# A change to a kernel

A Trainium2 kernel in raw Bass. Each change is traced through the code before it is run; then its result is given, and at the end why.

## The inputs

From the reference program:

~~~python
kernel_name = 'mk_adaln_ffn_d2_seqx_r8_2a28cb'
~~~

The reference program's inputs, by name, type and shape:

~~~text
x: float32 [8, 128, 128]
cond_1024: float32 [8, 128]
L0_cond_W_in: float32 [128, 128]
L0_cond_b_in: float32 [128]
L0_cond_Wih0: float32 [384, 128]
L0_cond_Whh0: float32 [384, 128]
L0_cond_bih0: float32 [384]
L0_cond_bhh0: float32 [384]
L0_cond_Wih1: float32 [384, 128]
L0_cond_Whh1: float32 [384, 128]
L0_cond_bih1: float32 [384]
L0_cond_bhh1: float32 [384]
L0_cond_W_out: float32 [128, 128]
L0_cond_b_out: float32 [128]
L0_cond_W_gate: float32 [128, 128]
L0_cond_b_gate: float32 [128]
L0_ffn_W_router: float32 [8, 128]
L0_ffn_W_gate: float32 [8, 512, 128]
L0_ffn_W_up: float32 [8, 512, 128]
L0_ffn_W_down: float32 [8, 128, 512]
L1_cond_base_layer: float32 [128, 128]
L1_cond_w1: float32 [128, 128]
L1_cond_b1: float32 [128]
L1_cond_w2: float32 [128, 2048]
L1_cond_b2: float32 [2048]
L1_cond_ln_g: float32 [128]
L1_cond_ln_b: float32 [128]
L1_ffn_w1: float32 [512, 128]
L1_ffn_b1: float32 [512]
L1_ffn_w2: float32 [128, 512]
L1_ffn_b2: float32 [128]
~~~

## The kernel

This version passes the check below. Parts that the changes do not touch are left out, as marked.

~~~python
from contextlib import ExitStack
import concourse.bass as bass
from concourse import mybir
ALU = mybir.AluOpType
ACT = mybir.ActivationFunctionType
F32 = mybir.dt.float32
F16 = mybir.dt.float16
BF16 = mybir.dt.bfloat16
AX_X = mybir.AxisListType.X
B = 8
T = 128
D = 128
E = 8
F = 512
FB = F // D
R = 8
STEPS = 16
TOK = STEPS * B
CHUNKS = T // STEPS
N = T * B
LAG = 5
GROUP = 4
SLOTS = T + LAG
START = 6
PIECE = 256
W_SCALE = 2.0 ** 12
H_SCALE = 2.0 ** 14
GRU_UNSCALE = 1.0 / (W_SCALE * H_SCALE)
EW_SCALE = 2.0 ** 10
O_SCALE = 2.0 ** 8
MOE_UNSCALE = 1.0 / (EW_SCALE * O_SCALE)
ROUND = 1.5 * 2.0 ** 23
EPS = 1e-5
MIN_RANGE = 1e-6
QP = 127.0
assert LAG == GROUP + 1
PAD = (GROUP + 1) * B
V_BIN, V_BGATE, V_BOUT, V_LNG, V_LNB, V_CB1, V_B1, V_CB2 = 0, 1, 2, 3, 4, 5, 6, 10
VECS = 26
R_, Z_, N_ = 0, 1, 2
IH, HH = 0, 1
def wait_count(eng, semaphore, count):
    if not isinstance(count, int) or count > 0:
        eng.wait_ge(semaphore, count)
def expert_of(c, s):
    k = (s - START) % 16
    return (c - 1 if s >= START else c - 2), k // 2, k % 2
def experts_before(c, s, n):
    chunk, e, _ = expert_of(c, s)
    return (chunk, e - n) if e >= n else (chunk - 1, e - n + E)
def is_chunk(c):
    return not isinstance(c, int) or 0 <= c < CHUNKS
def has_l1(c, s):
    return not isinstance(c, int) or 0 <= c * STEPS + s - LAG < T
def active(c, s):
    return 0 if is_chunk(c) else 1, 2 if has_l1(c, s) else 1
def has_step(c, s):
    return is_chunk(c) or has_l1(c, s)
def place(s):
    return (s - 1) // GROUP % 2, (s - 1) % GROUP
def by_gate(weights):
    return weights[:, :, :].rearrange("p k (g d) -> p k g d", g=3)
def misc_before(c):
    return CHUNKS + (3 * c - 4 if c > 1 else 0) if isinstance(c, int) else c * 3 + (CHUNKS + 2 - 6)
def pieces_of(c, s):
    k = c * STEPS + s - 4
    return range(2 * k, 2 * k + 2) if 0 <= k < E * 2 * F // PIECE // 2 else ()
COND_PE = {-1: (0, 1), 9: (2,), 10: (3,), 11: (4,), 12: (5,), 14: (6,), 16: (7,), 17: (8,)}
COND_DVE = {-1: (0, 1, 2), 13: (3,), 15: (4,), 17: (5,), 18: (6, 7), 19: (8,)}
GELU_TILES = [(f, slice(0, 2)) for f in range(FB - 1)] + [(FB - 1, slice(0, 1)), (FB - 1, slice(1, 2))]
QUARTERS = (0, 1, 2, 3)
QUANT_DVE = {0: 0, 2: 1, 3: 2, 4: 3, 5: 4, 6: 5}
def build(nc, xT, x_tok, first, gru0, gru1, proj, gate_up, down, cond_rows, biases, cond_w2, ffn, out):
    with ExitStack() as ctx:
        def sb(name, shape, dt=F32):
            return ctx.enter_context(nc.sbuf_tensor(name, shape, dt))
        def sem(name):
            return ctx.enter_context(nc.semaphore(name))
        first_sb = sb("first_sb", [D, 2 * D + B + VECS])
        w_in = first_sb[:, 0:D]
        condT = first_sb[:, D:D + B]
        c_w1 = first_sb[:, D + B + VECS:]
        def vec(k, n=1):
            return first_sb[:, D + B + k:D + B + k + n]
        xT_sb = sb("xT_sb", [D, N])
        x1_tok = sb("x1_tok", [D, CHUNKS, D])
# ... lines 87 to 90 left out
        gu_f = sb("gu_f", [D, E, 2 * F])
# ... lines 92 to 97 left out
        ones_f = sb("ones_f", [1, D])
        ident = sb("ident", [D, D])
        batch_mask = sb("batch_mask", [B * R, B])
        expert_no = sb("expert_no", [D, E])
        expert_no_i = sb("expert_no_i", [D, E], mybir.dt.int32)
        pow_half = sb("pow_half", [B, 1])
        warm = sb("warm", [D, 1])
        gru_hi = [sb(f"gru_hi{i}", [D, 2, 3 * D], F16) for i in range(2)]
        gru_lo = [sb(f"gru_lo{i}", [D, 2, 3 * D], F16) for i in range(2)]
        bias_f = sb("bias_f", [D, 4 * D])
        bias_hi = sb("bias_hi", [D, 4 * D], F16)
        bias_parts = sb("bias_parts", [D, 4 * D], F16)
        bias_on = sb("bias_on", [D, 2, GROUP * B], F16)
        mix = sb("mix", [D, 2, TOK])
        mix_hi = sb("mix_hi", [D, N + PAD], F16)
        mix_lo = sb("mix_lo", [D, N + PAD], F16)
        factors = sb("factors", [D, 2, 2, 24])
        addends = sb("addends", [D, 2, 24])
        z_gate = sb("z_gate", [D, 2, B])
        state = sb("state", [D, 2, 2, 24])
        parts = sb("parts", [D, 2 * GROUP, 2, 24], F16)
        gated = sb("gated", [D, STEPS, B])
        cond_gate = sb("cond_gate", [D, B])
        gain = sb("gain", [D, B])
        gu_hi = sb("gu_hi", [D, E, 2 * F], F16)
        gu_lo = sb("gu_lo", [D, E, 2 * F], F16)
        oT = sb("oT", [D, TOK])
# ... lines 125 to 167 left out
        q_step = sb("q_step", [D, 2])
        q_inv = sb("q_inv", [D, 2])
        out_step = sb("out_step", [D, 2])
        gelu_bias = sb("gelu_bias", [D, FB])
        b2_step = sb("b2_step", [D, D])
        x1_b2 = sb("x1_b2", [D, CHUNKS, D])
        o_sb = sb("o_sb", [D, CHUNKS, D])
        p_rz = ctx.enter_context(nc.psum_tensor("p_rz", [D, 2, 512], F32))
        p_n = ctx.enter_context(nc.psum_tensor("p_n", [D, 2, 512], F32))
        rz_at = p_rz[:, :, 0:32 * GROUP].rearrange("p k (t g l b) -> p k t g l b", g=2, l=2, b=B)
        n_at = p_n[:, :, 0:48 * GROUP].rearrange("p k (t l b a) -> p k t l b a", l=2, b=B, a=3)
        PRE = 48 * GROUP
        p_gu = ctx.enter_context(nc.psum_tensor("p_gu", [D, 2, 512], F32))
        p_ym = ctx.enter_context(nc.psum_tensor("p_ym", [D, 2, 512], F32))
        p_gate, p_up, p_y, p_misc = p_gu[:, 0, :], p_gu[:, 1, :], p_ym[:, 0, :], p_ym[:, 1, :]
        ffn1_banks = [p_rz, p_n, p_ym, p_gu]
        ffn2_banks = [p_rz[:, 0, :], p_rz[:, 1, :], p_n[:, 0, :], p_n[:, 1, :]]
        got = {k: sem(f"got_{k}") for k in
               ("first", "x0", "x", "gru0", "gru1", "proj", "cond", "c_w2", "ffn", "x_tok", "bias", "down")}
        got_gu = [sem(f"got_gu{e}") for e in range(E)]
        bias_cleared = sem("bias_cleared")
        const_ready = sem("const_ready")
        iota_ready = sem("iota_ready")
        split_hi = sem("split_hi")
        split_lo = sem("split_lo")
# ... lines 193 to 198 left out
        misc_taken = sem("misc_taken")
# ... lines 200 to 202 left out
        rz_ready = sem("rz_ready")
        nsum_ready = sem("nsum_ready")
        gates_ready = sem("gates_ready")
        z_ready = sem("z_ready")
        pre_ready = sem("pre_ready")
        kept_ready = sem("kept_ready")
        cand_ready = sem("cand_ready")
# ... lines 210 to 217 left out
        router_step = sem("router_step")
# ... lines 219 to 221 left out
        gu_lo_ready = sem("gu_lo_ready")
# ... lines 223 to 263 left out
        def _(sp):
# ... lines 265 to 268 left out
            for p in (0, D // 2):
                sp.dma_start(bias_raw[p:p + 33:32, :, :], biases).then_inc(got["bias"], 16)
            sp.dma_start(xT_sb[:, 0:TOK], xT[:, 0:TOK]).then_inc(got["x0"], 16)
            sp.dma_start(xT_sb[:, TOK:N], xT[:, TOK:N]).then_inc(got["x"], 16)
            sp.dma_start(gru_f[1][:, :, :], gru1).then_inc(got["gru1"], 16)
            sp.dma_start(proj_sb[:, :], proj).then_inc(got["proj"], 16)
            sp.dma_start(c_w2[:, :, :], cond_w2).then_inc(got["c_w2"], 16)
            for e in range(2):
                sp.dma_start(gu_f[:, e, :], gate_up[:, e, :]).then_inc(got_gu[e], 16)
            sp.dma_start(ffn_sb[:, :], ffn).then_inc(got["ffn"], 16)
            for e in range(2, E):
                sp.dma_start(gu_f[:, e, :], gate_up[:, e, :]).then_inc(got_gu[e], 16)
            sp.dma_start(down_f[:, :, :, :], down).then_inc(got["down"], 16)
            sp.dma_start(x1_tok[:, :, :], x_tok).then_inc(got["x_tok"], 16)
# ... lines 283 to 288 left out
        def _(pe):
            def prefill(layer_no, s, slots, moving_hi, moving_lo, first):
                bank_no, at = place(s)
                hi, lo, on = gru_hi[layer_no], gru_lo[layer_no], bias_on[:, layer_no, 0:slots * B]
                for g in (R_, Z_, N_):
                    if g == N_:
                        dst = n_at[:, bank_no, at:at + slots, layer_no, :, 2]
                    else:
                        dst = rz_at[:, bank_no, at:at + slots, g, layer_no, :]
                    pe.matmul(dst, bias_parts[:, g * D:(g + 1) * D], on,
                              start=first and g in (R_, N_), stop=False, skip_group_check=True)
                    w = slice(g * D, (g + 1) * D)
                    pe.matmul(dst, hi[:, IH, w], moving_hi, start=False, stop=False, skip_group_check=True)
                    pe.matmul(dst, lo[:, IH, w], moving_hi, start=False, stop=False, skip_group_check=True)
                    pe.matmul(dst, hi[:, IH, w], moving_lo, start=False, stop=False, skip_group_check=True)
                pe.matmul(n_at[:, bank_no, at:at + slots, layer_no, :, 0], bias_parts[:, 3 * D:4 * D],
                          on, start=False, stop=False, skip_group_check=True)
            def input0(c, s, slots):
                at = bass.ds(c * TOK + s * B, slots * B)
                prefill(0, s, slots, mix_hi[:, at], mix_lo[:, at], True)
            def input1(c, s):
                k = c * STEPS + s
                if isinstance(c, int) and k == LAG:
                    pe.wait_ge(split_lo, 2)
                pe.wait_ge(lo_ready, k - 1)
                ring = (s - LAG) % (2 * GROUP)
                h = parts[:, ring:ring + GROUP, 0, :]
                prefill(1, s, GROUP, h[:, :, 2:24:3], h[:, :, 1:24:3], False)
            def step(c, s):
                k, ring = c * STEPS + s, (s - 1) % (2 * GROUP)
                bank_no, at = place(s)
                layers = range(*active(c, s))
                wait_count(pe, hi_ready, k)
                for i in layers:
                    h_hi = parts[:, ring, i, 2:24:3]
                    for g in (R_, Z_):
                        for w in (gru_hi[i], gru_lo[i]):
                            pe.matmul(rz_at[:, bank_no, at, g, i, :], w[:, HH, g * D:(g + 1) * D], h_hi,
                                      start=False, stop=False, skip_group_check=True)
                    pe.matmul(n_at[:, bank_no, at, i, :, 0], gru_lo[i][:, HH, 2 * D:3 * D], h_hi,
                              start=False, stop=False, skip_group_check=True)
                wait_count(pe, lo_ready, k)
                for i in layers:
                    for g in (R_, Z_):
                        last = pe.matmul(rz_at[:, bank_no, at, g, i, :],
                                         gru_hi[i][:, HH, g * D:(g + 1) * D], parts[:, ring, i, 1:24:3],
                                         start=False, stop=False, skip_group_check=True)
                last.then_inc(rz_ready, 1)
                for i in layers:
                    both = parts[:, ring, i, :].rearrange("p (b k) -> p b k", k=3)[:, :, 1:3]
                    last = pe.matmul(n_at[:, bank_no, at, i, :, 0:2], gru_hi[i][:, HH, 2 * D:3 * D], both,
                                     start=False, stop=False, skip_group_check=True)
                last.then_inc(nsum_ready, 1)
            def mixed(k):
                wait_count(pe, misc_taken, k)
                pe.matmul(p_misc[:, 0:TOK], w_in, xT_sb[:, k * TOK:(k + 1) * TOK], start=True, stop=False)
                pe.matmul(p_misc[:, 0:TOK].rearrange("p (t b) -> p t b", b=B), ident[:, :],
                          condT.rearrange("p (a b) -> p a b", a=1).to_broadcast([D, STEPS, B]),
                          start=False, stop=True).then_inc(misc_written, 1)
            def expert_products(which, c, s):
                chunk, e, _ = expert_of(c, s)
                if not is_chunk(chunk):
                    return
                bank_, ready = (p_gate, gate_ready) if which == 0 else (p_up, up_ready)
                j = chunk * E + e
                x_hi, x_lo = o_hi[:, bass.ds(chunk * TOK, TOK)], o_lo[:, bass.ds(chunk * TOK, TOK)]
                if which == 0:
                    if e == 0:
                        pe.wait_ge(o_lo_ready, chunk + 1)
                    if isinstance(chunk, int) and chunk == 0:
                        pe.wait_ge(gu_lo_ready, 4 * (e + 1))
                    wait_count(pe, gate_read, j)
                else:
                    wait_count(pe, hidden_ready, j)
                for f, product in ((n // 3, n % 3) for n in range(3 * FB)):
                    w = slice(which * F + f * D, which * F + (f + 1) * D)
                    last = pe.matmul(bank_[:, f * D:(f + 1) * D], (gu_hi, gu_lo, gu_hi)[product][:, e, w],
                                     (x_hi, x_hi, x_lo)[product], start=product == 0, stop=product == 2)
                last.then_inc(ready, 1)
            def down_proj(c, s, before, blocks):
                chunk, e = experts_before(c, s, before)
                if is_chunk(chunk):
                    j = chunk * E + e
                    if blocks[0] == 0:
# ... lines 373 to 381 left out
            def cond_step(n):
                if n == 0:
                    pe.wait_ge(c_dve, 7)
                    pe.transpose(p_gate[:, 0:B], ln_x[:, :], ident[0:B, 0:B]).then_inc(c_pe, 1)
                elif n == 1:
                    pe.wait_ge(c_dve, 8)
                    pe.matmul(p_gate[:, 0:B], c_w1, ae[:, :], start=True, stop=True).then_inc(c_pe, 1)
                elif n < 6:
                    if n == 2:
# ... lines 391 to 403 left out
                else:
                    half = n - 7
                    pe.wait_ge(c_pool, 2)
                    for b in range(4):
                        last = pe.matmul((p_gate, p_up)[half][:, b * D:(b + 1) * D], ab_T[:, 0:D],
                                         b_T[:, 4 * half + b, :], start=True, stop=True)
                    last.then_inc(c_pe, 1)
            def slot(c, s):
                if has_l1(c, s) and s % GROUP == LAG % GROUP:
                    input1(c, s)
                if has_step(c, s):
                    step(c, s)
                if is_chunk(c) and s % GROUP == GROUP - 1:
                    if isinstance(c, int) and s == STEPS - LAG:
                        pe.wait_ge(mix_ready, 2 if c == 0 else CHUNKS)
                    input0(c, s + 2, GROUP)
                if isinstance(c, int) and c == 0:
                    if s == 1:
                        pe.wait_ge(got["x"], 16)
                    if s == 2:
                        pe.wait_ge(got["proj"], 16)
                        pe.matmul(p_y[:, 0:B], w_gate, condT, start=True, stop=True).then_inc(gate_done, 1)
                    if 1 <= s < CHUNKS:
                        mixed(s)
                if s == LAG and is_chunk(c - 1):
                    pe.wait_ge(gated_ready, c * STEPS)
                    pe.wait_ge(misc_taken, misc_before(c))
                    pe.matmul(p_misc[:, 0:TOK], w_out, gated[:, :, :].rearrange("p t b -> p (t b)"),
                              start=True, stop=True).then_inc(o_projected, 1)
                if s == START and is_chunk(c - 1):
                    pe.wait_ge(misc_taken, misc_before(c) + 1)
                    pe.matmul(p_misc[:, 0:E], oT[:, :], w_router, start=True, stop=True)\
                        .then_inc(logits_ready, 1)
                if s == START + 5 and is_chunk(c - 2):
                    pe.wait_ge(acc_ready, (c - 1) * E)
                    pe.wait_ge(misc_taken, misc_before(c) + (2 if is_chunk(c - 1) else 0))
                    pe.transpose(p_misc[:, 0:D], acc[:, 1, :], ident[:, :]).then_inc(x1_transposed, 1)
                if expert_of(c, s)[2] == 0:
                    expert_products(0, c, s)
                    down_proj(c, s, 2, (0, 1, 2))
                else:
                    down_proj(c, s, 2, (3,))
                    expert_products(1, c, s)
                if isinstance(c, int) and c < 2:
                    for n in COND_PE.get(c * STEPS + s, ()):
                        cond_step(n)
            pe.wait_ge(iota_ready, 1)
            for n in COND_PE[-1]:
                cond_step(n)
            pe.wait_ge(got["first"], 16)
            pe.wait_ge(got["x0"], 16)
            mixed(0)
            pe.wait_ge(init_done, 1)
            pe.wait_ge(split_lo, 1)
            pe.wait_ge(bias_step, 5)
            pe.wait_ge(mix_ready, 1)
            input0(0, 0, 1)
            input0(0, 1, GROUP)
            for s in range(16):
                slot(0, s)
            for s in range(16):
                slot(1, s)
            with pe.Fori(2, CHUNKS) as c:
                for s in range(16):
                    slot(c, s)
            for s in range(16):
                slot(CHUNKS, s)
            for s in range(START + 6):
                slot(CHUNKS + 1, s)
            pe.wait_ge(misc_taken, misc_before(CHUNKS + 1) + 1)
            pe.wait_ge(c_dve, 16)
            for b in range(B):
# ... lines 476 to 479 left out
            def all_max(k):
                pe.wait_ge(part_max_ready, k + 1)
                pe.transpose(p_y[0:1, 0:D], part_top[:, k:k + 1], ident[:, :]).then_inc(max_turned, 1)
                pe.wait_ge(row_max_ready, k + 1)
                pe.matmul(p_y[:, 256:257], ones_f[:, :], row_top[:, k:k + 1], start=True, stop=True)\
                    .then_inc(max_spread, 1)
# ... lines 486 to 507 left out
        def _(act):
            def gru(c, s):
                k, (bank_no, at) = c * STEPS + s, place(s)
                l0, l1 = active(c, s)
                act.wait_ge(rz_ready, k + 1)
                act.activation(factors[:, :, l0:l1, 2:24:3], rz_at[:, bank_no, at, :, l0:l1, :],
                               ACT.Sigmoid, scale=GRU_UNSCALE).then_inc(gates_ready, 1)
                wait_count(act, kept_ready, k)
                act.activation(z_gate[:, l0:l1, :], rz_at[:, bank_no, at, Z_, l0:l1, :],
                               ACT.Sigmoid, scale=-GRU_UNSCALE).then_inc(z_ready, 1)
                act.wait_ge(pre_ready, k + 1)
                act.activation(addends[:, l0:l1, 0:24:3],
                               p_n[:, bank_no, PRE + 24 * l0 + 2:PRE + 24 * l1:3], ACT.Tanh,
                               scale=GRU_UNSCALE).then_inc(cand_ready, 1)
            def mixed(k):
                act.wait_ge(misc_written, k + 1)
                wait_count(act, mix_ready, k - 1)
                act.activation(mix[:, k % 2, :], p_misc[:, 0:TOK], ACT.Tanh, bias=vec(V_BIN)).then_inc(misc_taken, 1)
                act.wait_ge(misc_taken, k + 1)
                act.activation(mix_hi[:, k * TOK:(k + 1) * TOK], mix[:, k % 2, :], ACT.Copy,
                               scale=H_SCALE).then_inc(mix_hi_ready, 1)
            def split_weights(layer_no):
                for gates, sign in ((slice(0, 3, 2), 1.0), (slice(1, 2), -1.0)):
                    last = act.activation(by_gate(gru_hi[layer_no])[:, :, gates, :],
                                          by_gate(gru_f[layer_no])[:, :, gates, :], ACT.Copy,
                                          scale=sign * W_SCALE)
                last.then_inc(split_hi, 1)
            def split_expert(piece):
                e, q = piece // 4, piece % 4
                if q == 0:
                    act.wait_ge(got_gu[e], 16)
                act.activation(gu_hi[:, e, q * 256:(q + 1) * 256], gu_f[:, e, q * 256:(q + 1) * 256], ACT.Copy,
                               scale=EW_SCALE).then_inc(gu_hi_ready, 1)
            def out_of_gate(c, s):
                chunk, e, part = expert_of(c, s)
                if is_chunk(chunk):
                    j = chunk * E + e
                    if part == 0:
                        act.wait_ge(gate_ready, j + 1)
                        wait_count(act, silu_ready, j)
                        act.activation(sig[:, :], p_gate[:, :], ACT.Sigmoid, scale=MOE_UNSCALE)
                    else:
                        act.activation(gate_c[:, :], p_gate[:, :], ACT.Copy, scale=MOE_UNSCALE)\
                            .then_inc(gate_read, 1)
            def slot(c, s):
                if has_step(c, s):
                    gru(c, s)
                if s == LAG and is_chunk(c - 1):
                    act.wait_ge(o_projected, c)
                    if not (isinstance(c, int) and c == 1):
                        act.wait_ge(logits_ready, c - 1)
                        act.wait_ge(o_lo_ready, c - 1)
                    act.activation(oT[:, :], p_misc[:, 0:TOK], ACT.Identity, bias=vec(V_BOUT))\
                        .then_inc(misc_taken, 1)
                    act.wait_ge(misc_taken, misc_before(c) + 1)
                    act.activation(o_hi[:, bass.ds((c - 1) * TOK, TOK)], oT[:, :], ACT.Copy, scale=O_SCALE)\
                        .then_inc(o_hi_ready, 1)
                out_of_gate(c, s)
                if s == START + 3 and is_chunk(c - 1):
                    act.wait_ge(gap_ready, c)
                    act.activation(top_w[:, 0:1], top_gap[:, :], ACT.Sigmoid, scale=-1.0)
                    act.activation(top_w[:, 1:2], top_gap[:, :], ACT.Sigmoid).then_inc(top_w_ready, 1)
                if s == START + 5 and is_chunk(c - 2):
                    act.wait_ge(x1_transposed, c - 1)
                    act.activation(x1T[:, bass.ds((c - 2) * TOK, TOK)], p_misc[:, 0:TOK], ACT.Copy)\
                        .then_inc(misc_taken, 1)
                if isinstance(c, int) and c < 2:
                    if c == 0 and 2 <= s <= CHUNKS:
                        mixed(s - 1)
                    if c == 0 and s == 1:
                        act.wait_ge(got["gru1"], 16)
                        split_weights(1)
                    if c == 0 and s == 3:
                        act.wait_ge(gate_done, 1)
                        act.activation(cond_gate[:, :], p_y[:, 0:B], ACT.Sigmoid, bias=vec(V_BGATE))\
                            .then_inc(gain_ready, 1)
                    for piece in pieces_of(c, s):
                        split_expert(piece)
# ... lines 586 to 588 left out
            act.wait_ge(c_pe, 2)
            act.activation(ch[:, :], p_gate[:, 0:B], ACT.Gelu, bias=vec(V_CB1)).then_inc(c_act, 1)
            act.wait_ge(got["gru0"], 16)
            split_weights(0)
# ... lines 593 to 611 left out
            for k, (f, halves) in enumerate(GELU_TILES):
                act.wait_ge(ffn1_ready, 2 * f + halves.stop)
                act.activation(ffn_h[:, f, halves.start * F:halves.stop * F].rearrange("p (h n) -> p h n", n=F),
                               ffn1_banks[f][:, halves, :], ACT.Gelu,
                               scale=out_step[:, 0:1], bias=gelu_bias[:, f:f + 1]).then_inc(gelu_ready, 1)
            act.wait_ge(step_ready, 3)
            for k, q in enumerate((2, 3)):
                at = slice(q * N // 4, (q + 1) * N // 4)
                act.activation(q_round[:, :, at], ffn_h[:, :, at], ACT.Copy,
                               scale=q_inv[:, 1:2], bias=ROUND).then_inc(h_rounded_act, 1)
            act.wait_ge(h_rounded_act, 2)
            act.activation(ffn_q[:, :, at], q_round[:, :, at], ACT.Copy, bias=-ROUND).then_inc(q_ready_act, 1)
        @block.vector
        def _(dve):
            def gru(c, s, between):
                k, buf, ring, (bank_no, at) = c * STEPS + s, s % 2, s % (2 * GROUP), place(s)
                l0, l1 = active(c, s)
                def flat(x):
                    return x[:, l0:l1, :].rearrange("p l k -> p (l k)")
                dve.wait_ge(gates_ready, k + 1)
                dve.wait_ge(nsum_ready, k + 1)
                dve.tensor_tensor_scan(p_n[:, bank_no, PRE + 24 * l0:PRE + 24 * l1], flat(factors[:, 0, :, :]),
                                       p_n[:, bank_no, 48 * at + 24 * l0:48 * at + 24 * l1],
                                       0.0, ALU.mult, ALU.add).then_inc(pre_ready, 1)
                dve.wait_ge(z_ready, k + 1)
                dve.tensor_tensor(addends[:, l0:l1, 2:24:3], z_gate[:, l0:l1, :],
                                  state[:, buf, l0:l1, 2:24:3], ALU.mult).then_inc(kept_ready, 1)
                between()
                dve.wait_ge(kept_ready, k + 1)
                dve.wait_ge(cand_ready, k + 1)
                dve.tensor_tensor_scan(flat(parts[:, ring, :, :]), flat(factors[:, 1, :, :]),
                                       flat(addends[:, :, :]), 0.0, ALU.mult, ALU.add).then_inc(hi_ready, 1)
                if has_l1(c, s):
                    wait_count(dve, gated_ready, k - LAG - 1)
                dve.tensor_tensor_scan(flat(state[:, 1 - buf, :, :]), flat(factors[:, 1, :, :]),
                                       flat(addends[:, :, :]), 0.0, ALU.mult, ALU.add).then_inc(state_ready, 1)
                dve.wait_ge(state_ready, k + 1)
                dve.tensor_tensor(parts[:, ring, l0:l1, 1:24:3], state[:, 1 - buf, l0:l1, 2:24:3],
                                  parts[:, ring, l0:l1, 2:24:3], ALU.subtract).then_inc(lo_ready, 1)
            def mixed_lo(k):
                dve.wait_ge(mix_hi_ready, k + 1)
                cols = slice(k * TOK, (k + 1) * TOK)
                dve.scalar_tensor_tensor(out=mix_lo[:, cols], in0=mix[:, k % 2, :], scalar=H_SCALE,
                                         in1=mix_hi[:, cols], op0=ALU.mult, op1=ALU.subtract)\
                    .then_inc(mix_ready, 1)
            def split_weights(layer_no):
                dve.wait_ge(split_hi, layer_no + 1)
                for kind in (IH, HH):
                    for gates, sign in ((slice(0, 3, 2), 1.0), (slice(1, 2), -1.0)):
                        last = dve.scalar_tensor_tensor(
                            out=by_gate(gru_lo[layer_no])[:, kind, gates, :],
                            in0=by_gate(gru_f[layer_no])[:, kind, gates, :], scalar=sign * W_SCALE,
                            in1=by_gate(gru_hi[layer_no])[:, kind, gates, :],
                            op0=ALU.mult, op1=ALU.subtract)
                last.then_inc(split_lo, 1)
            def split_expert(piece):
                e, q = piece // 4, piece % 4
                at = slice(q * 256, (q + 1) * 256)
                dve.wait_ge(gu_hi_ready, piece + 1)
                dve.scalar_tensor_tensor(out=gu_lo[:, e, at], in0=gu_f[:, e, at], scalar=EW_SCALE,
                                         in1=gu_hi[:, e, at], op0=ALU.mult, op1=ALU.subtract)\
                    .then_inc(gu_lo_ready, 1)
            def gate_times_up(c, s):
                chunk, e = experts_before(c, s, 1)
                if is_chunk(chunk):
                    j = chunk * E + e
                    dve.wait_ge(up_ready, j + 1)
                    dve.wait_ge(silu_ready, j + 1)
                    dve.scalar_tensor_tensor(out=hidden[:, e % 2, :], in0=p_up[:, :], scalar=MOE_UNSCALE,
                                             in1=silu[:, :], op0=ALU.mult, op1=ALU.mult)\
                        .then_inc(hidden_ready, 1)
            def add_expert(c, s):
                chunk, e = experts_before(c, s, 2)
                if is_chunk(chunk):
                    j = chunk * E + e
                    dve.wait_ge(y_ready, j + 1)
                    if e == 0:
                        dve.wait_ge(router_step, 7 * (chunk + 1))
                        if isinstance(chunk, int) and chunk == 0:
                            dve.wait_ge(got["x_tok"], 16)
                        old = x1_tok[:, bass.ds(chunk, 1), :].rearrange("p a d -> p (a d)")
                    else:
                        dve.wait_ge(acc_ready, j)
                        old = acc[:, 1 - e % 2, :]
                    if e == 1 and not (isinstance(chunk, int) and chunk == 0):
                        dve.wait_ge(x1_transposed, chunk)
                        dve.wait_ge(x1_kept, chunk)
                    dve.scalar_tensor_tensor(out=acc[:, e % 2, :], in0=p_y[:, 0:D], scalar=shares[:, e:e + 1],
                                             in1=old, op0=ALU.mult, op1=ALU.add).then_inc(acc_ready, 1)
            def router(c, part):
                n = 7 * (c - 1)
                if part == 0:
                    dve.wait_ge(logits_ready, c)
                    dve.tensor_copy(logits[:, :], p_misc[:, 0:E]).then_inc(misc_taken, 1)
                elif part == 1:
                    if not is_chunk(c):
                        dve.wait_ge(misc_taken, misc_before(c) + 2)
                    dve.max(top8[:, :], logits[:, :]).then_inc(router_step, 1)
                    dve.wait_ge(router_step, n + 1)
                    dve.tensor_tensor(top_gap[:, :], top8[:, 1:2], top8[:, 0:1], ALU.subtract)\
                        .then_inc(gap_ready, 1)
                elif part == 2:
                    if not is_chunk(c):
                        dve.wait_ge(router_step, n + 1)
                    dve.max_index(top8_at[:, :], top8[:, :], logits[:, :]).then_inc(router_step, 1)
                    dve.wait_ge(router_step, n + 2)
                    dve.tensor_copy(top8_no[:, :], top8_at[:, :]).then_inc(router_step, 1)
                elif part == 4:
                    dve.wait_ge(router_step, n + 3)
                    dve.wait_ge(top_w_ready, c)
                    for k in range(2):
                        dve.tensor_scalar(share[:, k, :], expert_no[:, :], top8_no[:, k:k + 1], top_w[:, k:k + 1],
                                          ALU.is_equal, ALU.mult).then_inc(router_step, 1)
                    dve.wait_ge(router_step, n + 5)
                    dve.tensor_tensor(shares[:, :], share[:, 0, :], share[:, 1, :], ALU.add)\
                        .then_inc(router_step, 2)
            def split_biases():
                dve.wait_ge(got["bias"], 32)
                b, raw = bias_f, bias_raw
                dve.tensor_tensor(b[:, 0:2 * D], raw[:, IH, 0:2 * D], raw[:, HH, 0:2 * D], ALU.add)\
# ... lines 732 to 743 left out
            def cond_step(n):
# ... lines 745 to 768 left out
                elif n == 3:
# ... lines 770 to 775 left out
                    dve.wait_ge(got["proj"], 16)
                    dve.tensor_tensor(base_id[:, :], base, ident[:, :], ALU.add).then_inc(c_dve, 1)
                elif n == 4:
                    dve.wait_ge(c_pe, 7)
                    dve.tensor_copy(ab_T[:, :], p_up[0:B * R, 0:2 * D]).then_inc(c_dve, 1)
                else:
                    half, quarter = (n - 5) // 2, (n - 5) % 2
# ... lines 783 to 791 left out
            def quant_weights(n):
                if n == 0:
                    dve.wait_ge(got["ffn"], 16)
                    for k in range(2):
                        dve.tensor_reduce(w_max[:, k:k + 1], ffn_sb[:, k * F:(k + 1) * F], AX_X, ALU.max,
                                          apply_absolute_value=True).then_inc(wq_dve, 1)
                elif n == 1:
                    dve.wait_ge(wq_pool, 1)
# ... lines 800 to 804 left out
                elif n < 4:
                    k = n - 2
                    dve.tensor_scalar(w_round[:, k, :], ffn_sb[:, k * F:(k + 1) * F], w_inv[:, k:k + 1], ROUND,
                                      ALU.mult, ALU.add).then_inc(wq_dve, 1)
                else:
                    k = n - 4
                    dve.wait_ge(wq_dve, 5 + k)
                    dve.tensor_scalar(w_q[:, k, :], w_round[:, k, :], -ROUND, None, ALU.add).then_inc(wq_dve, 1)
            def slot(c, s):
                def between():
                    if expert_of(c, s)[2] == 1:
                        add_expert(c, s)
                if has_step(c, s):
                    gru(c, s, between)
                else:
                    between()
                if s == LAG and is_chunk(c - 1):
                    dve.wait_ge(o_hi_ready, c)
                    at = bass.ds((c - 1) * TOK, TOK)
                    dve.scalar_tensor_tensor(out=o_lo[:, at], in0=oT[:, :], scalar=O_SCALE, in1=o_hi[:, at],
                                             op0=ALU.mult, op1=ALU.subtract).then_inc(o_lo_ready, 1)
                if START <= s <= START + 4 and is_chunk(c - 1):
                    router(c, s - START)
                if expert_of(c, s)[2] == 0:
                    gate_times_up(c, s)
                if isinstance(c, int) and c < 2:
                    if c == 0:
                        if 3 <= s <= CHUNKS + 1:
                            mixed_lo(s - 2)
                        if s == 2:
                            split_weights(1)
                        if s == 4:
                            dve.wait_ge(gain_ready, 1)
                            dve.tensor_scalar(gain[:, :], cond_gate[:, :], 1.0, 1.0 / H_SCALE, ALU.add, ALU.mult)\
                                .then_inc(gain_ready, 1)
                    elif s in QUANT_DVE:
                        quant_weights(QUANT_DVE[s])
                    for piece in pieces_of(c, s):
                        split_expert(piece)
                    for n in COND_DVE.get(c * STEPS + s, ()):
                        cond_step(n)
# ... lines 846 to 876 left out
            for h in range(2):
                dve.wait_ge(layer_applied, h + 1)
                dve.tensor_reduce(y_max[:, h:h + 1], (p_gate, p_up)[h], AX_X, ALU.max,
                                  apply_absolute_value=True).then_inc(y_max_ready, 1)
            dve.wait_ge(y_max_ready, 2)
            dve.tensor_tensor(part_top[:, 0:1], y_max[:, 0:1], y_max[:, 1:2], ALU.max).then_inc(part_max_ready, 1)
            def all_max(k):
                dve.wait_ge(max_turned, k + 1)
                dve.tensor_reduce(row_top[:, k:k + 1], p_y[0:1, 0:D], AX_X, ALU.max).then_inc(row_max_ready, 1)
                dve.wait_ge(max_spread, k + 1)
                dve.tensor_scalar(q_step[:, k:k + 1], p_y[:, 256:257], MIN_RANGE, 1.0 / QP, ALU.max, ALU.mult)\
                    .then_inc(q_step_ready, 1)
                dve.wait_ge(q_step_ready, k + 1)
                dve.reciprocal(q_inv[:, k:k + 1], q_step[:, k:k + 1]).then_inc(step_ready, 1)
                dve.tensor_tensor(out_step[:, k:k + 1], w_step[:, k:k + 1], q_step[:, k:k + 1], ALU.mult)\
                    .then_inc(step_ready, 1)
                dve.wait_ge(step_ready, 2 * k + 2)
# ... lines 894 to 902 left out
            for k, (f, halves) in enumerate(GELU_TILES):
                dve.wait_ge(gelu_ready, k + 1)
                dve.tensor_reduce(part_max[:, k:k + 1], ffn_h[:, f, halves.start * F:halves.stop * F], AX_X,
                                  ALU.max, apply_absolute_value=True).then_inc(tile_max_ready, 1)
            dve.wait_ge(tile_max_ready, len(GELU_TILES))
            dve.tensor_reduce(part_top[:, 1:2], part_max[:, :], AX_X, ALU.max).then_inc(part_max_ready, 1)
# ... lines 909 to 929 left out
        def _(pool):
            def silu_of_gate(c, s):
                chunk, e, part = expert_of(c, s)
                if is_chunk(chunk) and part == 1:
                    j = chunk * E + e
                    pool.wait_ge(gate_read, j + 1)
                    wait_count(pool, hidden_ready, j)
                    pool.tensor_tensor(silu[:, :], gate_c[:, :], sig[:, :], ALU.mult).then_inc(silu_ready, 1)
            def slot(c, s):
                if isinstance(c, int) and c == 0 and s == STEPS - 1:
                    pool.wait_ge(c_dve, 12)
                    pool.tensor_tensor(b_T[:, :, :],
                                       ab_T[:, D:2 * D].rearrange("p (a d) -> p a d", a=1)
                                       .to_broadcast([B * R, B, D]),
                                       batch_mask[:, :].rearrange("p (b a) -> p b a", a=1)
                                       .to_broadcast([B * R, B, D]), ALU.mult).then_inc(c_pool, 1)
                if isinstance(c, int) and c == 1 and s == 0:
                    pool.wait_ge(wq_dve, 2)
                    pool.partition_all_reduce(w_amax[:, :], w_max[:, :], D, bass.bass_isa.ReduceOp.absmax)\
                        .then_inc(wq_pool, 1)
                if has_l1(c, s):
                    count = c * STEPS + s - LAG
                    if isinstance(c, int) and count == 0:
                        pool.wait_ge(gain_ready, 2)
                    if s == LAG and not (isinstance(c, int) and c == 0):
                        pool.wait_ge(o_projected, c)
                    pool.wait_ge(state_ready, count + LAG + 1)
                    pool.tensor_tensor(gated[:, (s - LAG) % STEPS, :], state[:, (s + 1) % 2, 1, 2:24:3],
                                       gain[:, :], ALU.mult).then_inc(gated_ready, 1)
                silu_of_gate(c, s)
                if s == START + 5 and is_chunk(c - 2):
                    pool.wait_ge(acc_ready, (c - 1) * E)
                    pool.tensor_copy(x1_tok[:, bass.ds(c - 2, 1), :].rearrange("p a d -> p (a d)"), acc[:, 1, :])\
                        .then_inc(x1_kept, 1)
# ... lines 964 to 967 left out
            pool.memset(batch_mask[:, :], 1.0)
            pool.memset(ident[:, :], 0.0).then_inc(const_ready, 1)
            pool.wait_ge(const_ready, 1)
            pool.affine_select(out=ident[:, :], in_=ident[:, :], compare_op=ALU.not_equal, fill=1.0, base=0,
# ... lines 972 to 998 left out
def kernel(x, cond_1024, **w):
# ... lines 1000 to 1004 left out
    def col(v):
        return v.reshape(-1, D).T
    x_time = x.transpose(1, 0, 2).reshape(N, D)
    def gru(i):
        return np.stack([c[f"L0_cond_Wih{i}"].T, c[f"L0_cond_Whh{i}"].T], axis=1)
# ... lines 1010 to 1034 left out
    args = [nc.dram_tensor(k, a.shape, mybir.dt.from_np(a.dtype), kind="ExternalInput").ap()
            for k, a in arrays.items()]
    out = nc.dram_tensor("out", (TOK, CHUNKS, D), F32, kind="ExternalOutput").ap()
# ... lines 1038 to 1041 left out
~~~

## The check

Each version is built for the chip and then run in the instruction-level simulator with its race detector on. The run must end, and the outputs must be finite and agree with the reference within bounds. A version can fail by a data race, a semaphore race, a deadlock, NaN or inf, wrong values, a read of memory that it has not written, or a refusal by the build. The simulator fills memory that was never written with NaN and refuses most reads of bytes that still belong to an earlier tile.

## Change 1, to the kernel above

~~~diff
--- before.py
+++ after.py
@@ -20,9 +20,11 @@
 N = T * B
 LAG = 5
 GROUP = 4
+SPAN = 2 * GROUP
 SLOTS = T + LAG
 START = 6
-PIECE = 256
+PIECE = 512
+PIECES = 2 * F // PIECE
 W_SCALE = 2.0 ** 12
 H_SCALE = 2.0 ** 14
 GRU_UNSCALE = 1.0 / (W_SCALE * H_SCALE)
@@ -34,7 +36,7 @@
 MIN_RANGE = 1e-6
 QP = 127.0
 assert LAG == GROUP + 1
-PAD = (GROUP + 1) * B
+PAD = (SPAN + 1) * B
 V_BIN, V_BGATE, V_BOUT, V_LNG, V_LNB, V_CB1, V_B1, V_CB2 = 0, 1, 2, 3, 4, 5, 6, 10
 VECS = 26
 R_, Z_, N_ = 0, 1, 2
@@ -57,19 +59,19 @@
 def has_step(c, s):
     return is_chunk(c) or has_l1(c, s)
 def place(s):
-    return (s - 1) // GROUP % 2, (s - 1) % GROUP
+    return (s - 1) // SPAN % 2, (s - 1) % SPAN
 def by_gate(weights):
     return weights[:, :, :].rearrange("p k (g d) -> p k g d", g=3)
 def misc_before(c):
     return CHUNKS + (3 * c - 4 if c > 1 else 0) if isinstance(c, int) else c * 3 + (CHUNKS + 2 - 6)
 def pieces_of(c, s):
     k = c * STEPS + s - 4
-    return range(2 * k, 2 * k + 2) if 0 <= k < E * 2 * F // PIECE // 2 else ()
-COND_PE = {-1: (0, 1), 9: (2,), 10: (3,), 11: (4,), 12: (5,), 14: (6,), 16: (7,), 17: (8,)}
-COND_DVE = {-1: (0, 1, 2), 13: (3,), 15: (4,), 17: (5,), 18: (6, 7), 19: (8,)}
+    return (k,) if 0 <= k < E * PIECES else ()
+COND_PE = {-1: (0, 1), 9: (2,), 10: (3,), 11: (4,), 12: (5,), 14: (6,), 17: (7,), 18: (8,)}
+COND_DVE = {-1: (0, 1, 2), 13: (3,), 15: (4,), 18: (5,), 19: (6, 7), 20: (8,)}
 GELU_TILES = [(f, slice(0, 2)) for f in range(FB - 1)] + [(FB - 1, slice(0, 1)), (FB - 1, slice(1, 2))]
+QUANT_DVE = {1: 0, 5: 1, 6: 2, 7: 3, 8: 4, 9: 5}
 QUARTERS = (0, 1, 2, 3)
-QUANT_DVE = {0: 0, 2: 1, 3: 2, 4: 3, 5: 4, 6: 5}
 def build(nc, xT, x_tok, first, gru0, gru1, proj, gate_up, down, cond_rows, biases, cond_w2, ffn, out):
     with ExitStack() as ctx:
         def sb(name, shape, dt=F32):
@@ -107,7 +109,7 @@
         bias_f = sb("bias_f", [D, 4 * D])
         bias_hi = sb("bias_hi", [D, 4 * D], F16)
         bias_parts = sb("bias_parts", [D, 4 * D], F16)
-        bias_on = sb("bias_on", [D, 2, GROUP * B], F16)
+        bias_on = sb("bias_on", [D, 2, SPAN * B], F16)
         mix = sb("mix", [D, 2, TOK])
         mix_hi = sb("mix_hi", [D, N + PAD], F16)
         mix_lo = sb("mix_lo", [D, N + PAD], F16)
@@ -174,12 +176,13 @@
         o_sb = sb("o_sb", [D, CHUNKS, D])
         p_rz = ctx.enter_context(nc.psum_tensor("p_rz", [D, 2, 512], F32))
         p_n = ctx.enter_context(nc.psum_tensor("p_n", [D, 2, 512], F32))
-        rz_at = p_rz[:, :, 0:32 * GROUP].rearrange("p k (t g l b) -> p k t g l b", g=2, l=2, b=B)
-        n_at = p_n[:, :, 0:48 * GROUP].rearrange("p k (t l b a) -> p k t l b a", l=2, b=B, a=3)
-        PRE = 48 * GROUP
+        rz_at = p_rz[:, :, 0:32 * SPAN].rearrange("p k (t g l b) -> p k t g l b", g=2, l=2, b=B)
+        n_at = p_n[:, :, 0:48 * SPAN].rearrange("p k (t l b a) -> p k t l b a", l=2, b=B, a=3)
+        PRE = 48 * SPAN
         p_gu = ctx.enter_context(nc.psum_tensor("p_gu", [D, 2, 512], F32))
         p_ym = ctx.enter_context(nc.psum_tensor("p_ym", [D, 2, 512], F32))
         p_gate, p_up, p_y, p_misc = p_gu[:, 0, :], p_gu[:, 1, :], p_ym[:, 0, :], p_ym[:, 1, :]
+        mix_banks = [p_misc, p_up]
         ffn1_banks = [p_rz, p_n, p_ym, p_gu]
         ffn2_banks = [p_rz[:, 0, :], p_rz[:, 1, :], p_n[:, 0, :], p_n[:, 1, :]]
         got = {k: sem(f"got_{k}") for k in
@@ -311,6 +314,9 @@
                 if isinstance(c, int) and k == LAG:
                     pe.wait_ge(split_lo, 2)
                 pe.wait_ge(lo_ready, k - 1)
+                if place(s)[1]:
+                    pe.wait_ge(z_ready, k)
+                    pe.wait_ge(cand_ready, k)
                 ring = (s - LAG) % (2 * GROUP)
                 h = parts[:, ring:ring + GROUP, 0, :]
                 prefill(1, s, GROUP, h[:, :, 2:24:3], h[:, :, 1:24:3], False)
@@ -340,9 +346,10 @@
                                      start=False, stop=False, skip_group_check=True)
                 last.then_inc(nsum_ready, 1)
             def mixed(k):
-                wait_count(pe, misc_taken, k)
-                pe.matmul(p_misc[:, 0:TOK], w_in, xT_sb[:, k * TOK:(k + 1) * TOK], start=True, stop=False)
-                pe.matmul(p_misc[:, 0:TOK].rearrange("p (t b) -> p t b", b=B), ident[:, :],
+                wait_count(pe, misc_taken, k - 1)
+                dst = mix_banks[k % 2][:, 0:TOK]
+                pe.matmul(dst, w_in, xT_sb[:, k * TOK:(k + 1) * TOK], start=True, stop=False)
+                pe.matmul(dst.rearrange("p (t b) -> p t b", b=B), ident[:, :],
                           condT.rearrange("p (a b) -> p a b", a=1).to_broadcast([D, STEPS, B]),
                           start=False, stop=True).then_inc(misc_written, 1)
             def expert_products(which, c, s):
@@ -356,7 +363,7 @@
                     if e == 0:
                         pe.wait_ge(o_lo_ready, chunk + 1)
                     if isinstance(chunk, int) and chunk == 0:
-                        pe.wait_ge(gu_lo_ready, 4 * (e + 1))
+                        pe.wait_ge(gu_lo_ready, PIECES * (e + 1))
                     wait_count(pe, gate_read, j)
                 else:
                     wait_count(pe, hidden_ready, j)
@@ -413,10 +420,10 @@
                     input1(c, s)
                 if has_step(c, s):
                     step(c, s)
-                if is_chunk(c) and s % GROUP == GROUP - 1:
-                    if isinstance(c, int) and s == STEPS - LAG:
+                if is_chunk(c) and s % SPAN == SPAN - 1:
+                    if isinstance(c, int) and s == SPAN - 1:
                         pe.wait_ge(mix_ready, 2 if c == 0 else CHUNKS)
-                    input0(c, s + 2, GROUP)
+                    input0(c, s + 2, SPAN)
                 if isinstance(c, int) and c == 0:
                     if s == 1:
                         pe.wait_ge(got["x"], 16)
@@ -458,7 +465,7 @@
             pe.wait_ge(bias_step, 5)
             pe.wait_ge(mix_ready, 1)
             input0(0, 0, 1)
-            input0(0, 1, GROUP)
+            input0(0, 1, SPAN)
             for s in range(16):
                 slot(0, s)
             for s in range(16):
@@ -522,7 +529,8 @@
             def mixed(k):
                 act.wait_ge(misc_written, k + 1)
                 wait_count(act, mix_ready, k - 1)
-                act.activation(mix[:, k % 2, :], p_misc[:, 0:TOK], ACT.Tanh, bias=vec(V_BIN)).then_inc(misc_taken, 1)
+                act.activation(mix[:, k % 2, :], mix_banks[k % 2][:, 0:TOK], ACT.Tanh, bias=vec(V_BIN))\
+                    .then_inc(misc_taken, 1)
                 act.wait_ge(misc_taken, k + 1)
                 act.activation(mix_hi[:, k * TOK:(k + 1) * TOK], mix[:, k % 2, :], ACT.Copy,
                                scale=H_SCALE).then_inc(mix_hi_ready, 1)
@@ -533,10 +541,11 @@
                                           scale=sign * W_SCALE)
                 last.then_inc(split_hi, 1)
             def split_expert(piece):
-                e, q = piece // 4, piece % 4
+                e, q = piece // PIECES, piece % PIECES
+                at = slice(q * PIECE, (q + 1) * PIECE)
                 if q == 0:
                     act.wait_ge(got_gu[e], 16)
-                act.activation(gu_hi[:, e, q * 256:(q + 1) * 256], gu_f[:, e, q * 256:(q + 1) * 256], ACT.Copy,
+                act.activation(gu_hi[:, e, at], gu_f[:, e, at], ACT.Copy,
                                scale=EW_SCALE).then_inc(gu_hi_ready, 1)
             def out_of_gate(c, s):
                 chunk, e, part = expert_of(c, s)
@@ -562,11 +571,11 @@
                     act.wait_ge(misc_taken, misc_before(c) + 1)
                     act.activation(o_hi[:, bass.ds((c - 1) * TOK, TOK)], oT[:, :], ACT.Copy, scale=O_SCALE)\
                         .then_inc(o_hi_ready, 1)
-                out_of_gate(c, s)
-                if s == START + 3 and is_chunk(c - 1):
+                if s == START + 2 and is_chunk(c - 1):
                     act.wait_ge(gap_ready, c)
                     act.activation(top_w[:, 0:1], top_gap[:, :], ACT.Sigmoid, scale=-1.0)
                     act.activation(top_w[:, 1:2], top_gap[:, :], ACT.Sigmoid).then_inc(top_w_ready, 1)
+                out_of_gate(c, s)
                 if s == START + 5 and is_chunk(c - 2):
                     act.wait_ge(x1_transposed, c - 1)
                     act.activation(x1T[:, bass.ds((c - 2) * TOK, TOK)], p_misc[:, 0:TOK], ACT.Copy)\
@@ -665,8 +674,8 @@
                             op0=ALU.mult, op1=ALU.subtract)
                 last.then_inc(split_lo, 1)
             def split_expert(piece):
-                e, q = piece // 4, piece % 4
-                at = slice(q * 256, (q + 1) * 256)
+                e, q = piece // PIECES, piece % PIECES
+                at = slice(q * PIECE, (q + 1) * PIECE)
                 dve.wait_ge(gu_hi_ready, piece + 1)
                 dve.scalar_tensor_tensor(out=gu_lo[:, e, at], in0=gu_f[:, e, at], scalar=EW_SCALE,
                                          in1=gu_hi[:, e, at], op0=ALU.mult, op1=ALU.subtract)\
@@ -711,12 +720,10 @@
                     dve.tensor_tensor(top_gap[:, :], top8[:, 1:2], top8[:, 0:1], ALU.subtract)\
                         .then_inc(gap_ready, 1)
                 elif part == 2:
-                    if not is_chunk(c):
-                        dve.wait_ge(router_step, n + 1)
                     dve.max_index(top8_at[:, :], top8[:, :], logits[:, :]).then_inc(router_step, 1)
                     dve.wait_ge(router_step, n + 2)
                     dve.tensor_copy(top8_no[:, :], top8_at[:, :]).then_inc(router_step, 1)
-                elif part == 4:
+                elif part == 3:
                     dve.wait_ge(router_step, n + 3)
                     dve.wait_ge(top_w_ready, c)
                     for k in range(2):
@@ -814,6 +821,8 @@
                 def between():
                     if expert_of(c, s)[2] == 1:
                         add_expert(c, s)
+                    if s in (START, START + 2) and is_chunk(c - 1):
+                        router(c, s - START)
                 if has_step(c, s):
                     gru(c, s, between)
                 else:
@@ -823,7 +832,7 @@
                     at = bass.ds((c - 1) * TOK, TOK)
                     dve.scalar_tensor_tensor(out=o_lo[:, at], in0=oT[:, :], scalar=O_SCALE, in1=o_hi[:, at],
                                              op0=ALU.mult, op1=ALU.subtract).then_inc(o_lo_ready, 1)
-                if START <= s <= START + 4 and is_chunk(c - 1):
+                if s in (START + 1, START + 3) and is_chunk(c - 1):
                     router(c, s - START)
                 if expert_of(c, s)[2] == 0:
                     gate_times_up(c, s)
@@ -943,7 +952,7 @@
                                        .to_broadcast([B * R, B, D]),
                                        batch_mask[:, :].rearrange("p (b a) -> p b a", a=1)
                                        .to_broadcast([B * R, B, D]), ALU.mult).then_inc(c_pool, 1)
-                if isinstance(c, int) and c == 1 and s == 0:
+                if isinstance(c, int) and c == 1 and s == 2:
                     pool.wait_ge(wq_dve, 2)
                     pool.partition_all_reduce(w_amax[:, :], w_max[:, :], D, bass.bass_isa.ReduceOp.absmax)\
                         .then_inc(wq_pool, 1)
~~~

### Trace

1. Hunks in order.
 - Constants: `SPAN` = 8, `PIECE` = 512, `PIECES` = 2, `PAD` = 72. `place` now divides by 8.
 - `pieces_of` gives one piece per slot. `COND_PE`, `COND_DVE` and `QUANT_DVE` move later.
 - `bias_on`, `rz_at`, `n_at` and `PRE` are resized. `mix_banks` = p_misc, p_up.
 - PE: `input1` gains waits on z_ready and cand_ready; `mixed` alternates banks; the `gu_lo_ready` count, the `input0` schedule and the opening prefill change.
 - ACT: `mixed` reads the alternating bank, `split_expert` is wider, and the top_w pair goes to START+2, ahead of `out_of_gate`.
 - DVE: `split_expert` is wider, one router wait is removed, part 4 becomes part 3, and parts 0 and 2 run in `between`.
 - Pool: `partition_all_reduce` moves to slot 18.

2. PSUM sizes. `rz_at` uses 32*8 = 256 of 512 columns. `n_at` uses 384, and PRE+48 = 432. Both stay within one 2 KiB bank. SBUF grows by 128 bytes for the two mix tensors and 128 for `bias_on`, per partition.

3. Slot map. s=1..8 give bank 0, positions 0..7; s=9..15 give bank 1, 0..6; s=0 gives bank 1, position 7, since (-1)//8%2 = 1. So slot 16 of one chunk is s=0 of the next, with period 16. `input0(0,0,1)` fills bank 1 position 7 and `input0(0,1,8)` fills bank 0. At s=7 `input0(c,9,8)` fills bank 1 for 9..16; at s=15 `input0(c,17,8)` fills bank 0 for 17..24. Every slot is filled once before use.

4. Does a prefill's `start` erase live sums? By the Trainium skill's PSUM page, it clears the written bits of the whole bank. At s=7 bank 1 last held slot 0. PE's `step(c,7)` has waited `lo_ready` k, so slots through 6 are finished. At s=15 bank 0 last held slot 8, also finished. Layer 1 prefills for 9..12 and 13..16 come at s=9 and s=13, after the clear, so they overwrite once and then accumulate. In c=8, slots 1..4 rest on the fill from c=7, s=15.

5. Can PE write a bank that ACT or DVE still reads? `input0` at s=7 targets bank 1 while step 7 is read in bank 0; at s=15 the banks are swapped. `input1` at s=9 writes bank 1 after step 8 in bank 0, and at s=1 bank 0 after step 0 in bank 1. At s=5 and s=13 it writes the bank of the previous step. There `place(s)[1]` is 4, so the new lines apply: `pe.wait_ge(z_ready, k)` and `pe.wait_ge(cand_ready, k)`. With k=5, z_ready 5 covers the last p_rz read of step 4 and cand_ready 5 the last p_n read. The DVE scan precedes cand through pre_ready. These need only step 4 from PE, already issued, so no cycle arises.

6. Mix ranges. c=0, s=7 reads columns 72..136, crossing into chunk 1, and `mix_ready` 2 is awaited; DVE gives it at slot 3. s=15 reads 136..200, inside chunk 1. c=1, s=7 reads 200..264 after `mix_ready` 8, reached at DVE slot 9. c=7, s=15 reads 1032..1096, exactly N+72. The initialisation of the pad and of `bias_on` is in left-out lines.

7. Alternating banks. `mixed(k)` waits misc_taken k-1: at k=2 it needs 1, the read of k=0 in p_misc; at k=3 it needs 2, the read of k=1 in p_up. ACT reads the same `k % 2` bank after misc_written k+1. At k=7 the bank is p_up. The next w_out matmul on p_misc waits misc_before(1) = 8, all reads.

8. Who else uses p_up? Expert 0 of chunk 0 starts at slot 22. DVE n=4 reads p_up behind c_pe 7, which PE n=6 at slot 14 supplies. PE `step(0,14)` waits hi_ready 14, which needs ACT's tanh of step 13, later on ACT than `mixed(7)` in slot 8. For slots 10 and up the same chain closes it. At slot 9, n=2 could precede that ACT read; its destination in `cond_step` is left out, so nothing follows from it.

9. Conditioning moves. PE n=7 at 17 writes p_gate and n=8 at 18 writes p_up. DVE n=5 at 18, n=6 and 7 at 19, n=8 at 20 follow them. Experts take p_gate at slot 22, where PE's `step` has waited lo_ready 22, given by DVE in slot 21, beyond n=8. Pool's c_pool increment at slot 15 precedes PE n=7.

10. Quantization. DVE n=0 at 17 raises wq_dve to 2; Pool reduces at 18; DVE n=1 at 21 waits wq_pool. Meanwhile DVE slot 19 needs gated_ready 13, which Pool slot 17 already gave; slot 20 needs 14, after the reduction. No circular wait. The later steps at 22..25 keep their spacing.

11. Weight pieces. k runs 0..15 in slots 4..19; piece 15 is e=7, q=1, columns 512..1024. Expert e waits 2*(e+1) increments, both its halves. Coverage is complete.

12. Router part 0 in `between` at s=6 waits logits_ready c. PE issues that matmul after step 6, needing only ACT's oT read from s=5. Part 1 reads `logits` at s=7 with DVE's state_ready wait from slot 6 in between, behind the copy on its FIFO queue; for c=8 the misc_taken wait remains. Is the removed wait needed? Part 1 itself executes `dve.wait_ge(router_step, n + 1)` before top_gap, so part 2 sees top8. Counts remain 1+1+1+2+2 = 7.

13. Earlier top_w and shares. ACT at s=8 waits gap_ready c from DVE slot 7; DVE slot 7 needs nothing from ACT slot 8. Part 3 at s=9 waits top_w_ready. Could it overwrite `shares` too soon? At s=9 `add_expert` handles e=7 of chunk c-2, inside `between`, before part 3. Its read is earlier on DVE, and the shares write follows the n+5 wait on still later ops. The first new use is e=0 at s=11, behind router_step 7*(chunk+1).

14. Weighing. No printed line shows a fault. The riskiest new access is the half-bank `input1` prefill at s=5 and 13, closed by `pe.wait_ge(z_ready, k)` and `pe.wait_ge(cand_ready, k)`. The residual doubt is a p_up conflict at slot 9 in unseen code, along with the unseen initialisations. The forecast is a pass.

Verdict before the run: it passes the check (chance of passing: 83 in 100).

### Result

The version passed the check.

## Why change 1 passed

A near version failed with a data race:

~~~text
PsumBankConflict: PSUM bank conflict (core 0): Activation READ(p_rz) and the earlier PE WRITE(p_rz) both use PSUM bank 0, partitions 0-31, and nothing orders them: the earlier instruction is PE instruction #87 and engine Activation is only synchronized with PE instructions through #76.
Prior Instruction I-195 :  PE Matmult out=[dt.float32@p_rz_set+152:[[1024, 128], [32, 4], [1, 8]]] in=[dt.float16@parts_set+1:[[384, 128], [48, 4], [3, 8]], dt.float16@gru_hi1_set+128:[[768, 128], [1, 128]]] start_tensor_calc=False stop_tensor_calc=False tile_size=(128, 128) tile_position=(0, 0) 
[cut]
~~~

From that version to this one:

~~~diff
--- before.py
+++ after.py
@@ -315,4 +315,7 @@
                     pe.wait_ge(split_lo, 2)
                 pe.wait_ge(lo_ready, k - 1)
+                if place(s)[1]:
+                    pe.wait_ge(z_ready, k)
+                    pe.wait_ge(cand_ready, k)
                 ring = (s - LAG) % (2 * GROUP)
                 h = parts[:, ring:ring + GROUP, 0, :]
~~~

The place most exposed is layer 1's prefill at slots 5 and 13. With `SPAN` 8, `place(4)` is (0, 3) and `place(5)` is (0, 4), so `input1(0, 5)` writes the bank that step 4 has just used. `pe.wait_ge(lo_ready, k - 1)` asks only for 4, which covers slots 0 to 3. In the old kernel `place(5)` was (1, 0), another bank, which protected the same prefill.

The near version lacks exactly the two added waits. Its message names a PE write at `p_rz_set+152`. That is 4*32 + 16 + 8: position 4, gate Z, layer 1, four positions, with input `parts_set+1`, hence `input1(0, 5)`. The Activation read is likely step 4's gates sigmoid into `factors`, which waits on `rz_ready`.

In the passing version `z_ready` 5 covers that read and the later `z_gate` read. `cand_ready` 5 covers the tanh read of `p_n`, and through `pre_ready` DVE's scan there; no run shown isolates this second wait (not run).

The deciding rule is bank × quadrant, whatever the columns. The message applies it, and the Trainium skill's PSUM page states that two engines there at once raise a hardware error.

The trace in hindsight. The forecast was right. Step 5 decided it: it found the shared bank at s=5 and s=13, and matched `z_ready` and `cand_ready` of 5 to step 4's readers. The recounts hold: columns 1032 to 1096, `gated_ready` 13 from Pool slot 17, router counts summing to 7. Step 8 left slot 9's `cond_step` destination open, and step 6 the pad and `bias_on` initialisation; the pass settles both for the simulator. Steps 8, 9 and 10 also lean on partly left-out `cond_step` and `quant_weights` bodies.

To carry over. When a larger group lets a prefill land in a PSUM bank that the previous step used, check that PE waits for every ScalarE and VectorE access of that step to the bank, even at disjoint columns.
